# A change to a kernel

A Trainium2 kernel in raw Bass. Each change is traced through the code before it is run; then its result is given, and at the end why.

## The inputs

From the reference program:

~~~python
kernel_name = 'mk_metaformer_d2_conv_nchw768_r4_c6d681'
~~~

The reference program's inputs, by name, type and shape:

~~~text
x: float32 [8, 192, 32, 32]
L0_conv_proj_w: float32 [192, 192, 3, 3]
L0_conv_proj_b: float32 [192]
L0_conv_off_w: float32 [18, 192, 3, 3]
L0_conv_off_b: float32 [18]
L0_conv_mask_w: float32 [9, 192, 3, 3]
L0_conv_mask_b: float32 [9]
L0_conv_gamma: float32 [192]
L0_conv_beta: float32 [192]
L0_ffn_router_w: float32 [16, 192]
L0_ffn_w1: float32 [192, 3072]
L0_ffn_w2: float32 [3072, 192]
L1_conv_qkv_w: float32 [192, 192]
L1_conv_temp: float32 [12, 1]
L1_conv_out_w: float32 [192, 192]
L1_conv_out_b: float32 [192]
L1_ffn_router_w: float32 [192, 8]
L1_ffn_w_gate: float32 [8, 192, 192]
L1_ffn_w_up: float32 [8, 192, 192]
L1_ffn_w_down: float32 [8, 192, 192]
L1_ffn_ws_gate: float32 [192, 768]
L1_ffn_ws_up: float32 [192, 768]
L1_ffn_ws_down: float32 [768, 192]
L1_ffn_sg_w: float32 [192, 1]
L1_ffn_sg_b: float32 [1]
~~~

## The kernel

This version passes the check below. Parts that the changes do not touch are left out, as marked.

~~~python
from contextlib import ExitStack
import concourse.bass as bass
from concourse import mybir
import numpy as np
ALU = mybir.AluOpType
ACT = mybir.ActivationFunctionType
AX = mybir.AxisListType
F32 = mybir.dt.float32
F16 = mybir.dt.float16
I32 = mybir.dt.int32
P = 128
NIMG, H, W, C = 8, 32, 32, 192
CA, CB = 128, 64
NTOK = NIMG * H * W
T = NTOK // P
TI = T // NIMG
ROWS = P // W
HP = H + 2
K9 = 9
NOM = 27
FRONT = W + 1
MAXOFF = float(H // 4)
CONV_K = K9 * C
CONV_M = -(-CONV_K // P)
E0, E1 = 16, 8
# ... lines 26 to 29 left out
CHUNK = 512
TC = CHUNK // P
NCHUNK = NTOK // CHUNK
HEADS, DH = 12, 16
LG = 16
HALF_UP = 2 * 192
SLOT_CHUNKS = (2 * NTOK + E1 * (CHUNK - 1)) // CHUNK
ROW = 2 * C
class Count:
    def __init__(self, eng, sem):
        self.eng, self.sem, self.n = eng, sem, 0
    def mark(self, ins):
        ins.then_inc(self.sem, 1)
        self.n = self.n + 1
    def wait(self):
        self.eng.wait_ge(self.sem, self.n)
    def link(self, ins):
        self.mark(ins)
        self.wait()
# ... lines 49 to 56 left out
    def sb(self, name, shape, dt=F32):
        return self.ctx.enter_context(self.nc.sbuf_tensor(f"{self.tag}_{name}", shape, dt))
    def ps(self, name, shape=(P, 512), dt=F32):
        return self.ctx.enter_context(self.nc.psum_tensor(f"{self.tag}_{name}", list(shape), dt))
    def sem(self, name):
        sem = self.nc.alloc_semaphore(f"{self.tag}_{name}")
        USED.append(sem)
        return sem
def bc(ap, n):
    return ap.unsqueeze(2).to_broadcast([ap.shape[0], ap.shape[1], n])
def at(t, n=1):
    return bass.ds(t, n)
# ... lines 69 to 81 left out
    ch.link(dve.scalar_tensor_tensor(out=var, in0=tmp, scalar=0.25, in1=var,
                                     op0=ALU.mult, op1=ALU.add))
def stage_offsets(nc, io, X, xn, st, ident, om, bias, grid, table):
    with ExitStack() as ctx:
        k = Kit(nc, ctx, "off")
        mean, rstd, tmp = (k.sb(n, [P, 2, TI]) for n in ("mean", "rstd", "tmp"))
        RING = 4
# ... lines 89 to 95 left out
        zero = k.sb("zero", [FRONT, 4 * C])
# ... lines 97 to 102 left out
        s_var, s_sd, s_xd = k.sem("variance_ready"), k.sem("std_ready"), k.sem("tile_normalised")
        s_tab = [k.sem(f"table_written{u}") for u in range(2)]
        s_border, s_next = k.sem("table_border"), k.sem("next_stage_loaded")
        s_tp, s_hi, s_lo = k.sem("transposed"), k.sem("hi_ready"), k.sem("lo_ready")
        s_shift, s_shift_hi = k.sem("shifted"), k.sem("hi_shifted")
# ... lines 108 to 166 left out
            def reciprocal(g, u):
                dve.wait_ge(s_sd, g + 1)
                nc.vector.reciprocal(rstd[:, u], rstd[:, u]).then_inc(s_ch, 1)
                dve.wait_ge(s_ch, (g + 1) * LINKS)
# ... lines 171 to 302 left out
        self.nc, self.om, self.bias, self.grid, self.wts, self.idx = k.nc, om, bias, grid, wts, idx
# ... lines 304 to 318 left out
        fl, om, grid = self.fl[:, cols], self.om[:, t0:t1, :], self.grid[:, :, cols]
# ... lines 320 to 340 left out
        ch.link(v.scalar_tensor_tensor(out=t, in0=f["by"], scalar=float(W), in1=f["bx"], op0=ALU.mult, op1=ALU.add))
# ... lines 342 to 371 left out
        s_conv, s_y, s_sum, s_zero, s_sums = k.sem("conv_done"), k.sem("y_ready"), k.sem("y_summed"), k.sem("sum_zeroed"), k.sem("sums")
# ... lines 373 to 375 left out
        rows = lambda m: min(P, CONV_K - m * P)
# ... lines 377 to 534 left out
        par = k.sb("par", [P, 3, C])
        mean, var, scale, shift = (k.sb(n, [P, 1, C]) for n in ("mean", "var", "scale", "shift"))
        s_in, s_ch, s_var, s_sd = k.sem("loaded"), k.sem("dve_chain"), k.sem("variance_ready"), k.sem("std_ready")
# ... lines 538 to 619 left out
        self.s_in = [k.sem(f"piece_loaded{i}") for i in range(self.NB)]
# ... lines 621 to 642 left out
def stage_route(nc, io, tag, X, st, xh, xl, xb, comb_t, ident, eps, router, nexp, topk, parts, halves, shared_bias=None):
    with ExitStack() as ctx:
        k = Kit(nc, ctx, tag)
        RING = 4
        NR = router.shape[1]
        mean, rstd, tmp = k.sb("mean", [P, T]), k.sb("rstd", [P, T]), k.sb("tmp", [P, T])
        xd = k.sb("xd", [P, RING, C])
        RSCALE = 64.0
        rf = k.sb("rf", [P, 2, NR])
        rs = k.sb("rs", [P, 2, 2, NR], F16)
        prob = k.sb("prob", [P, T, LG])
        rest = k.sb("rest", [P, T, LG])
        top = k.sb("top", [P, T, 8])
        red = k.sb("red", [P, T])
        sgb = k.sb("sgb", [P, 1])
        comb = rest
# ... lines 659 to 662 left out
        ps_l = k.ps("logits", [P, T * 2 * LG])
        s_w, s_ch = k.sem("router_loaded"), k.sem("dve_chain")
        s_var, s_sd, s_xd = k.sem("variance_ready"), k.sem("std_ready"), k.sem("tile_normalised")
        s_tp, s_hi, s_lo, s_log = k.sem("transposed"), k.sem("hi_ready"), k.sem("lo_ready"), k.sem("logits_ready")
        s_comb, s_ct, s_cc, s_st = k.sem("comb_ready"), k.sem("comb_turned"), k.sem("comb_copied"), k.sem("comb_stored")
        s_rs, s_part = k.sem("router_split"), k.sem("lo_logits_copied")
        s_sub, s_exp, s_sgb = k.sem("logits_shifted"), k.sem("exp_done"), k.sem("bias_loaded")
# ... lines 670 to 689 left out
        def _(dve):
# ... lines 691 to 719 left out
            lg = ps_l[:].rearrange("p (t c) -> p t c", c=2 * LG)
# ... lines 721 to 758 left out
        def _(act):
# ... lines 760 to 769 left out
            lg = ps_l[:].rearrange("p (t c) -> p t c", c=2 * LG)
# ... lines 771 to 779 left out
        def _(pe):
# ... lines 781 to 785 left out
            def logits(t):
                pe.wait_ge(s_lo, RING + t + 1)
                out = ps_l[:, at(t * 2 * LG, 2 * NR)]
                ra, rb = (rs[:, b].rearrange("p s e -> p (s e)") for b in range(2))
                nc.tensor.matmul(out, xh[:, at(t * P, P)], ra, start=True, stop=False)
                nc.tensor.matmul(out, xl[:, at(t * P, P)], ra, start=False, stop=False)
                nc.tensor.matmul(out, xb[:, at(t * P, P)], rb, start=False, stop=True).then_inc(s_log, 1)
# ... lines 793 to 809 left out
def stage_ffn(nc, tag, X, xh, xl, xb, comb_t, up, gate, down, loads, func, st=None, out=None):
    with ExitStack() as ctx:
# ... lines 812 to 922 left out
        def _(dve):
            v = nc.vector
            def scale(i, m):
# ... lines 926 to 940 left out
            def low(b, n):
                dve.wait_ge(s_hh, b + 1)
                v.tensor_tensor(hl[:, n % HB], hf[:, n % HB], hh[:, n % HB], ALU.subtract).then_inc(s_hl, 1)
# ... lines 944 to 947 left out
            with dve.Fori(0, NCHUNK) as i:
# ... lines 949 to 959 left out
                if st is not None:
                    dve.wait_ge(s_acc, TC + (i + 1) * TC)
                    for j in range(TC):
                        v.bn_stats(st[:, at(i * TC + j), :], X[:, at(i * TC + j), :])
            dve.wait_ge(s_hl, 1 + NCHUNK * NH + SKEW - 1)
class Plan:
# ... lines 966 to 974 stand in the diff
PHASE_A = NCHUNK // 2
REGION = NTOK + CHUNK
K_ROUTED = PHASE_A * NSH
K_LAST = K_ROUTED + 2 * SLOT_CHUNKS
HRING = 4
XBUF = 4
class Hidden:
    def __init__(self, phase, chunk, par, n, k, res, buf=0):
        self.phase, self.chunk, self.par, self.n, self.k, self.res = phase, chunk, par, n, k, res % HRING
# ... lines 984 to 986 left out
    def later(self, d):
        per = 2 if self.routed else NSH
        n, over = (self.n + d) % per, (self.n + d) // per
        chunk, phase, buf = self.chunk + over, self.phase, self.buf + over
        if over and isinstance(chunk, int) and chunk == (PHASE_A, SLOT_CHUNKS, NCHUNK)[phase]:
            if phase == 2:
                return None
            phase, chunk, buf = phase + 1, (0, PHASE_A)[phase], 0
        return Hidden(phase, chunk, (self.par + over) % 2, n, self.k + d, self.res + d, buf)
def walk_hidden(eng, step, group=None):
    def shared(phase, chunk, par, k):
        for n in range(NSH):
            step(Hidden(phase, chunk, par, n, k + n, par * NSH + n if phase == 0 else 2 + (1 - par) * NSH + n))
# ... lines 1000 to 1011 stand in the diff
        if group is not None:
            group(XBUF * g, XBUF + 1)
        for u in range(XBUF):
# ... lines 1015 to 1019 left out
    with eng.Fori(0, PHASE_A // 2 - 1) as g:
        for u in range(2):
            shared(2, 2 * g + u + PHASE_A, 1 - u, (2 * g + u) * NSH + K_LAST)
    for i in range(NCHUNK - 2, NCHUNK):
        shared(2, i, 1 - i % 2, (i - PHASE_A) * NSH + K_LAST)
# ... lines 1025 to 1061 stand in the diff
        SIDE = 2 * C
        side_logits = [o[0][:, SIDE:SIDE + TI * NR] for o in ps_o]
        side_rank = [o[1][:, SIDE:SIDE + TI * E1 + E1] for o in ps_o]
        s_in, s_ch, s_plan = k.sem("loaded"), k.sem("setup_chain"), k.sem("plan_chain")
        s_var, s_sd, s_nb, s_rs = k.sem("variance_ready"), k.sem("std_ready"), k.sem("bias_ready"), k.sem("router_split")
        s_set, s_zero, s_clear = k.sem("triangle_set"), k.sem("zero_row_set"), k.sem("first_rows_cleared")
        s_gate, s_up, s_act = k.sem("gate_ready"), k.sem("up_ready"), k.sem("activated")
        s_hf, s_hh, s_hl, s_used = k.sem("hidden_ready"), k.sem("hi_ready"), k.sem("lo_ready"), k.sem("hidden_used")
# ... lines 1070 to 1078 stand in the diff
        s_got = [k.sem(f"gathered{i}") for i in range(GR)]
# ... lines 1080 to 1090 stand in the diff
            sp.sem_inc(s_used, HRING)
            sp.sem_inc(s_acc, 2)
            sp.sem_inc(s_yc, 2)
# ... lines 1094 to 1096 left out
            sp.dma_start(rf[:, 0], router[0:CA]).then_inc(s_in, 16)
            sp.dma_start(rf[0:CB, 1], router[CA:C]).then_inc(s_in, 16)
            sp.dma_start(rf[CB:P, 1], router[CA:C]).then_inc(s_in, 16)
# ... lines 1100 to 1105 stand in the diff
                sp.dma_start(xrow[q * CHUNK:(q + 1) * CHUNK].rearrange("(t p) c -> p t c", p=P),
                             row[:, TC * q % RR:TC * q % RR + TC, :]).then_inc(s_rst, 16)
                sp.wait_ge(s_rst, 16 * (q + 1))
                if q > 1:
                    sp.wait_ge(s_xt[q % 2], 48 * (q // 2))
                for a, dst in enumerate((xh, xb, xl)):
                    sp.dma_start_transpose(dst[:, q * CHUNK:(q + 1) * CHUNK].unsqueeze(1),
                                           xrow[q * CHUNK:(q + 1) * CHUNK, a * P:(a + 1) * P]).then_inc(s_xt[q % 2], 16)
# ... lines 1114 to 1116 left out
            def turned(r, u):
                for a in range(3):
                    sp.dma_start_transpose(xr[:, u, a, :].unsqueeze(1),
                                           xs[at(r, CHUNK), a * P:(a + 1) * P]).then_inc(s_xr[u], 16)
            def keep(c, u):
                sp.wait_ge(s_yc, 2 + c + 1)
                sp.dma_start(ys[at(c * CHUNK, CHUNK)].rearrange("(t p) c -> p t c", p=P),
                             yst[:, u].rearrange("p (t c) -> p t c", c=C)).then_inc(s_ys[u], 16)
# ... lines 1125 to 1127 left out
            sp.wait_ge(s_zero, 1)
            sp.wait_ge(s_tab, 1)
            ends = nc.values_load_multi_w_load_instructions(
# ... lines 1131 to 1137 stand in the diff
            rows = chunk_rows(0, 2 * XBUF)
            for c in range(XBUF):
                turned(rows[c], c)
            for c in range(XBUF):
                reload(c, c, rows[c + XBUF])
                if c > 0:
                    keep(c - 1, (c - 1) % 2)
            with sp.Fori(1, SLOT_CHUNKS // XBUF - 1) as g:
                rows = chunk_rows(XBUF * g + XBUF, XBUF)
# ... lines 1147 to 1150 left out
            rows = chunk_rows(c0 + XBUF, SLOT_CHUNKS - c0 - XBUF)
# ... lines 1152 to 1155 left out
            for i in range(NCHUNK):
                sp.wait_ge(s_acc, 2 + i + 1)
                sp.wait_ge(s_cb, (i + 1) * TC)
                sp.dma_start(out[i * CHUNK:(i + 1) * CHUNK].rearrange("(t p) c -> p t c", p=P),
                             X[:, i * TC:(i + 1) * TC, :]).then_inc(s_out, 16)
# ... lines 1161 to 1167 stand in the diff
            nc.gpsimd.affine_select(out=lower[:], in_=lower[:], compare_op=ALU.is_gt, fill=0.0, base=0,
                                    pattern=[[1, P]], channel_multiplier=-1).then_inc(s_set, 1)
            for t in range(T):
                if t % TI == 0:
                    pool.wait_ge(s_slot, t // TI + 1)
# ... lines 1173 to 1181 stand in the diff
                if t >= GR:
                    pool.wait_ge(s_cb, t - GR + 1)
# ... lines 1184 to 1190 stand in the diff
                wa_h, wa_l, wbb, wbl = gu
                x_h, x_l, x_b = x
                cols = at(off, P)
# ... lines 1194 to 1198 left out
            def logits(g, par, begin=False):
                for sem in s_xt:
                    pe.wait_ge(sem, 48 * (g + 1))
                for j in range(TI):
                    o, cols = side_logits[par][:, j * NR:(j + 1) * NR], at((g * TI + j) * P, P)
                    terms = [(x, rs[:, b, s]) for x, b in ((xh, 0), (xl, 0), (xb, 1)) for s in range(2)]
                    for m, (x, r) in enumerate(terms):
                        last = nc.tensor.matmul(o, x[:, cols], r, start=(begin and j == 0 and m == 0),
                                                stop=(m == len(terms) - 1), skip_group_check=True)
                last.then_inc(s_log, 1)
            def ranks(g, par, begin=False):
                pe.wait_ge(s_mask, g + 1)
                nc.tensor.matmul(side_rank[par][:, 0:TI * E1], lower[:], mask[:].rearrange("p t e -> p (t e)"),
                                 start=begin, stop=False, skip_group_check=True)
                for j in range(TI):
                    n = TI - j
                    last = nc.tensor.matmul(side_rank[par][:, (j + 1) * E1:], ones[:],
                                            mask[:, j, :].unsqueeze(1).to_broadcast([P, n, E1]),
                                            start=False, stop=(j == TI - 1), skip_group_check=True)
                last.then_inc(s_rank, 1)
# ... lines 1219 to 1222 left out
            def hidden(b, e=None):
# ... lines 1224 to 1232 left out
                if b.n == 0:
                    pe.wait_ge(s_xr[b.buf], (b.chunk - b.buf) * (48 // XBUF) + 48)
# ... lines 1235 to 1238 left out
            def down(b):
                pe.wait_ge(s_hl, b.k + 1)
                if b.n == 0:
                    if b.routed:
                        pe.wait_ge(s_acc, 2 + PHASE_A - 1 + b.par)
                        pe.wait_ge(s_yc, b.chunk + 1)
                    else:
                        if b.phase == 2:
                            pe.wait_ge(s_yc, 2 + SLOT_CHUNKS - b.par)
                        if b.phase == 0:
                            pe.wait_ge(s_slot, b.chunk + 1)
                        pe.wait_ge(s_acc, b.chunk + 1)
# ... lines 1251 to 1263 left out
            def step(b):
                ahead = b.later(2)
                if ahead is not None and ahead.routed:
                    if not b.routed and ahead.n == 0:
                        pe.wait_ge(s_tab, 1)
                        load_experts(0, 1)
                    hidden(ahead, experts[0][b.buf + 1 if b.routed else 0])
                elif ahead is not None:
# ... lines 1272 to 1283 stand in the diff
            for n in range(2):
                hidden(Hidden(0, 0, 0, n, n, n))
            ranks(0, 0, True)
            walk_hidden(pe, step, load_experts)
        @block.scalar
        def _(act):
# ... lines 1290 to 1309 stand in the diff
                r = slice(0, CB if b.narrow else P)
                nc.scalar.activation(hg[r, b.n % 2], ps_g[b.n % 2][r, :], ACT.Silu).then_inc(s_act, 1)
            def high(b):
# ... lines 1313 to 1315 left out
                nc.scalar.activation(hh[r, b.res], hf[r, b.res], ACT.Copy).then_inc(s_hh, 1)
# ... lines 1317 to 1322 left out
            def step(b):
                for f, d in ((activate, 2), (high, 1)):
# ... lines 1325 to 1340 stand in the diff
            high(first[0])
            walk_hidden(act, step)
        @block.vector
        def _(dve):
# ... lines 1345 to 1351 stand in the diff
            dve.sem_inc(s_rs, 1)
            dve.wait_ge(s_sd, 1)
            ch.link(v.reciprocal(plan.rstd[:], plan.rstd[:]))
            ch.link(v.scalar_tensor_tensor(out=plan.nbias[:], in0=plan.mean[:], scalar=-1.0, in1=plan.rstd[:],
# ... lines 1356 to 1424 stand in the diff
                lc.link(v.tensor_copy(part[:], whole[:]))
                lc.link(v.tensor_tensor(full[:, 0], part[:], full[:, 0], ALU.is_lt))
                lc.link(v.tensor_tensor(full[:, 0], full[:, 0], part[:], ALU.add))
                lc.link(v.tensor_tensor(pair[:], before[:], full[:].to_broadcast([P, E1, E1]), ALU.mult))
                lc.link(v.tensor_reduce(first[:], pair[:], AX.X, ALU.add))
                lc.link(v.tensor_tensor(last_of[:, 0], first[:], full[:, 0], ALU.add))
# ... lines 1431 to 1459 stand in the diff
                    dve.wait_ge(s_up, (b.k + 1, K_ROUTED + b.chunk + 1, b.k + 1 - SLOT_CHUNKS)[b.phase])
                if b.narrow:
                    v.tensor_tensor(hf[0:CB, b.res], ps_g[1][CB:P, :], hg[0:CB, 1], ALU.mult).then_inc(s_hf, 1)
                else:
                    v.tensor_tensor(hf[:, b.res], ps_u[b.n % 2][:], hg[:, b.n % 2], ALU.mult).then_inc(s_hf, 1)
            def low(b):
                dve.wait_ge(s_hh, b.k + 1)
                if b.narrow:
                    v.tensor_tensor(hh[CB:P, b.res], hf[0:CB, b.res], hh[0:CB, b.res], ALU.subtract).then_inc(s_hl, 1)
                else:
                    v.tensor_tensor(hl[:, b.res], hf[:, b.res], hh[:, b.res], ALU.subtract).then_inc(s_hl, 1)
# ... lines 1471 to 1479 left out
                last.then_inc(s_acc, 1)
            def add_routed(b, j):
# ... lines 1482 to 1491 stand in the diff
                if ahead is not None:
                    mult(ahead)
# ... lines 1494 to 1504 stand in the diff
                    if b.n == 4:
                        place(b.chunk + AHEAD_ROUTE, 1 - b.par)
                if b.phase == 2:
                    if b.n == 0:
                        dve.wait_ge(s_acc, 2 + b.chunk)
                    for j in TILES_AT[b.n]:
                        add_routed(b, j)
# ... lines 1512 to 1518 stand in the diff
                mult(b)
            low(first_two[0])
            place(0, 0)
            walk_hidden(dve, step)
            dve.wait_ge(s_hl, K_LAST + PHASE_A * NSH)
            dve.wait_ge(s_acc, 2 + NCHUNK)
def stage_attention(nc, io, X, st, ident, spare, parts, halves):
    with ExitStack() as ctx:
        k = Kit(nc, ctx, "att")
        RING, HALF = 4, CHUNK
        N = H * W
        HT = TI * HEADS
        mean, rstd, tmp = k.sb("mean", [P, T]), k.sb("rstd", [P, T]), k.sb("tmp", [P, T])
        xd = k.sb("xd", [P, TI, C])
# ... lines 1533 to 1542 left out
        red = k.sb("red", [P, TI])
# ... lines 1544 to 1546 left out
        ps_q = [[k.ps(f"q{h}{b}") for b in "ab"] for h in range(2)]
# ... lines 1548 to 1551 left out
        s_in, s_ch0, s_ch = k.sem("loaded"), k.sem("setup_chain"), k.sem("dve_chain")
        s_var, s_sd, s_xd = k.sem("variance_ready"), k.sem("std_ready"), k.sem("tile_normalised")
        s_turn, s_xt, s_q, s_w = k.sem("half_turned"), k.sem("half_copied"), k.sem("qkv_half"), k.sem("w_half_kept")
        s_r, s_s, s_sub, s_exp = k.sem("norms_ready"), k.sem("head_sums"), k.sem("logits_shifted"), k.sem("exp_done")
# ... lines 1556 to 1583 left out
        def _(dve):
# ... lines 1585 to 1605 left out
            def softmax(g, ch):
                dve.wait_ge(s_s, 1 + g + 1)
                lg = ps_s[:, 0:HT].rearrange("p (t h) -> p t h", h=HEADS)
# ... lines 1609 to 1619 left out
            def values(g, u, ch):
                dve.wait_ge(s_o, 1 + 4 * g)
                for h in range(2):
                    dve.wait_ge(s_sum, 1 + 2 * g + h + 1)
                    cols = slice(h * HALF, (h + 1) * HALF)
                    for b in range(2):
                        r = slice(0, ROWSB[b])
                        v.tensor_tensor(val[r, b, cols], w[r, u, b, cols], pib[r, h, b], ALU.mult)
                        last = v.scalar_tensor_tensor(out=scr[r, b], in0=w2[r, u, b, cols], scalar=1.0, in1=pib[r, h, b],
                                                      op0=ALU.mult, op1=ALU.mult, accum_out=dot[r, b, h:h + 1])
                    last.then_inc(s_vh, 1)
                    dve.wait_ge(s_vh, 2 * g + h + 1)
                a, s = att[:, :, 0], att[:, :, 1]
                ch.link(v.tensor_tensor(a, dot[:, :, 0], dot[:, :, 1], ALU.add))
                ch.link(v.scalar_tensor_tensor(out=s, in0=psum_pi[:, :, 0], scalar=1e-8, in1=psum_pi[:, :, 1],
                                               op0=ALU.add, op1=ALU.add))
                ch.link(v.reciprocal(s, s))
                ch.link(v.tensor_tensor(a, a, s, ALU.mult))
                ch.link(v.tensor_scalar(a, a, 1.0, None, ALU.add))
                ch.link(v.reciprocal(a, a))
                for b in range(2):
                    r = slice(0, ROWSB[b])
                    last = v.tensor_scalar(wos[r, b], wo[r, b], att[r, b, 0:1], -1.0, ALU.mult, ALU.mult)
                ch.link(last)
                dve.sem_inc(s_fold, 1)
# ... lines 1645 to 1677 left out
        def _(act):
# ... lines 1679 to 1700 left out
            def exp(g):
                act.wait_ge(s_sub, 1 + g + 1)
                nc.scalar.activation(z[:], z[:], ACT.Exp).then_inc(s_exp, 1)
# ... lines 1704 to 1800 left out
def program(nc, io, out):
    table = nc.dram_tensor("corner_table", (NTOK + FRONT, 4 * C), F32, kind="Internal").ap()
    USED.clear()
    with ExitStack() as ctx:
        k = Kit(nc, ctx, "all")
        X = k.sb("x", [P, T, C])
# ... lines 1807 to 1811 left out
        with ExitStack() as early:
            ke = Kit(nc, early, "early")
            bias = ke.sb("bias", [P, 1, NOM])
            xn, free = Y[:, 0:2 * TI, :], Y[:, 2 * TI:, :].rearrange("p t c -> p (t c)")
            n_om, n_grid = T * NOM, 3 * T * K9
            om = free[:, 0:n_om].rearrange("p (t o) -> p t o", o=NOM)
# ... lines 1818 to 1838 left out
        with ExitStack() as ffn:
# ... lines 1840 to 1850 left out
            xs = nc.dram_tensor("slot_rows", (E1 * REGION, ROW), F16, kind="Internal").ap()
# ... lines 1852 to 1866 left out
def layouts(i):
# ... lines 1868 to 1876 left out
    shared = np.concatenate([sg, su], 2)
    return {
# ... lines 1879 to 1893 left out
        "headmask": f((np.arange(C)[:, None] // DH == np.arange(HEADS)).astype(np.float32)),
        "router1": f(np.concatenate([ar["L1_ffn_router_w"], ar["L1_ffn_sg_w"]], 1)),
# ... lines 1896 to 1901 stand in the diff
        "wsd": f(ar["L1_ffn_ws_down"]),
    }
def kernel(**inputs):
# ... lines 1905 to 1908 left out
    io = {n[3:]: nc.dram_tensor(n, a.shape, mybir.dt.from_np(a.dtype), kind="ExternalInput").ap()
# ... lines 1910 to 1912 left out
    got = run_bass_kernel_spmd(nc, [arrays], core_ids=[0]).results[0]["out"]
    return np.ascontiguousarray(got.reshape(NIMG, H * W, C).transpose(0, 2, 1)).reshape(NIMG, C, H, W)
~~~

## The check

Each version is built for the chip and then run in the instruction-level simulator with its race detector on. The run must end, and the outputs must be finite and agree with the reference within bounds. A version can fail by a data race, a semaphore race, a deadlock, NaN or inf, wrong values, a read of memory that it has not written, or a refusal by the build. The simulator fills memory that was never written with NaN and refuses most reads of bytes that still belong to an earlier tile. The race detector takes semaphore waits and drains, with what follows from them, as order. Queue order serves between TensorE's matmuls and transposes, except in the row-tile case below; on another engine it does not order a compute instruction's write after an earlier compute instruction's read, whatever the distance. It also counts as data races, when nothing orders them, two engines on one PSUM bank and 32-partition quadrant, reads included; two matmuls from different row tiles of one tiling mode into one bank and quadrant; and two Pool instructions in which different Q7 cores both read or both write the same 16 partitions, the cores being counted from each operand's start partition. A wait on an engine's compute instruction covers its earlier compute instructions. Most reads of SBUF or PSUM bytes last written under another tensor's name are refused, padding included.

## Change 1, to the kernel above

~~~diff
--- before.py
+++ after.py
@@ -966,9 +966,8 @@
     def __init__(self, k):
         self.mean, self.rstd, self.nbias = (k.sb(n, [P, T]) for n in ("mean", "rstd", "nbias"))
         self.alpha = k.sb("alpha", [P, T])
-        self.gate = [k.sb(f"gate_{n}", [P, T]) for n in "ab"]
-        self.slot = [k.sb(f"slot_{n}", [P, T], I32) for n in "ab"]
-        self.result = [k.sb(f"result_{n}", [P, T], I32) for n in "ab"]
+        self.gate = k.sb("gates", [P, 2, T])
+        self.slot, self.result = (k.sb(n, [P, 2, T], I32) for n in ("slots", "results"))
         self.ends = k.sb("region_ends", [P, E1], I32)
         self.expert, self.rows = (k.sb(n, [P, SLOT_CHUNKS], I32) for n in ("chunk_expert", "chunk_rows"))
 NSH = HID1S // P
@@ -1000,12 +999,7 @@
     def routed(chunk, buf):
         for n in range(2):
             step(Hidden(1, chunk, buf % 2, n, K_ROUTED + chunk * 2 + n, buf % 2 * 2 + n, buf))
-    for i in range(2):
-        shared(0, i, i, i * NSH)
-    with eng.Fori(1, PHASE_A // 2 - 1) as g:
-        for u in range(2):
-            shared(0, 2 * g + u, u, (2 * g + u) * NSH)
-    for i in range(PHASE_A - 2, PHASE_A):
+    for i in range(PHASE_A):
         shared(0, i, i % 2, i * NSH)
     whole = SLOT_CHUNKS // XBUF * XBUF
     with eng.Fori(0, SLOT_CHUNKS // XBUF) as g:
@@ -1025,37 +1019,42 @@
 def stage_moe(nc, io, X, st, xh, xl, xb, plan, gu, down_r, down_s, xrow, xs, ys, out):
     with ExitStack() as ctx:
         k = Kit(nc, ctx, "moe")
-        XR, RR, GR = 4, 2 * TI, 8
+        XR, RR, GR = TI, 3 * TI, 8
         NR = E1 + 1
         RSCALE = 64.0
         hf = k.sb("hf", [P, HRING, CHUNK])
         hg = k.sb("hg", [P, 2, CHUNK])
         hh = k.sb("hh", [P, HRING, CHUNK], F16)
         hl = k.sb("hl", [P, HRING, CHUNK], F16)
-        xr = k.sb("xr", [P, XBUF, 3, CHUNK], F16)
-        xd = k.sb("xd", [P, XR, C])
+        ring = k.sb("ring", [P, RR * ROW], F16)
+        xr = ring[:, 0:XBUF * 3 * CHUNK].rearrange("p (b a n) -> p b a n", b=XBUF, a=3)
         yst = k.sb("y", [P, 2, TC * C])
-        zero = yst[:, 0].bitcast(F16)[:, 0:ROW]
-        row = xr[:].rearrange("p b a n -> p (b a n)").rearrange("p (r c) -> p r c", r=RR)
-        got = xr[:].rearrange("p b a n -> p (b a n)").bitcast(F32).rearrange("p (r s c) -> p r s c", r=GR, s=2)
+        xd = yst[:].rearrange("p u c -> p (u c)").rearrange("p (r c) -> p r c", r=XR)
+        zero = k.sb("zero_row", [P, 1, ROW], F16)
+        row = ring[:].rearrange("p (r c) -> p r c", r=RR)
+        got = ring[:, 0:GR * 4 * C].bitcast(F32).rearrange("p (r s c) -> p r s c", r=GR, s=2)
         rf, rs = k.sb("rf", [P, 2, NR]), k.sb("rs", [P, 2, 2, NR], F16)
         sgb, tmp = k.sb("sgb", [P, 1]), k.sb("tmp", [P, T])
-        NFILL = 8 - 2
-        prob, rest = k.sb("prob", [P, TI, LG]), k.sb("rest", [P, TI, LG])
-        ex, top, fill = k.sb("ex", [P, TI, NR]), k.sb("top", [P, TI, 8]), k.sb("fill", [P, 1, NFILL])
+        order = k.sb("order", [P, 1, E1])
+        pick, placed = k.sb("pick", [P, 2, TI, E1]), k.sb("placed", [P, 2, TI, E1])
+        left, seen = k.sb("left", [P, TI, E1]), k.sb("seen", [P, TI, E1])
+        best, rank_of = k.sb("best", [P, 2, TI]), k.sb("rank_of", [P, TI])
+        score, half = k.sb("score", [P, 2, TI]), k.sb("half", [P, 2, TI])
         mask = k.sb("mask", [P, TI, E1], F16)
         lower, ones = k.sb("lower", [P, P], F16), k.sb("ones", [P, P], F16)
-        comb, run, sel = (k.sb(n, [P, TI, E1]) for n in ("comb", "run", "sel"))
-        red, om, big, both = (k.sb(n, [P, TI]) for n in ("red", "om", "big", "both"))
-        base, base0 = k.sb("base", [P, 1, E1]), k.sb("base0", [P, 1, E1])
+        run, slot_f = k.sb("run", [P, 1, TI, E1]), k.sb("slot_f", [P, 2, TI])
+        rest = k.sb("rest", [P, 1, TI])
+        base, base0 = k.sb("base", [P, 2, E1]), k.sb("base0", [P, 1, E1])
         before, count = k.sb("before", [P, E1, E1]), k.sb("count", [P, SLOT_CHUNKS, 1])
         full, whole, part = k.sb("full", [P, 1, E1]), k.sb("whole", [P, E1], I32), k.sb("part", [P, E1])
         pair, first, last_of = k.sb("pair", [P, E1, E1]), k.sb("first", [P, E1]), k.sb("last_of", [P, 1, E1])
-        passed, over = (k.sb(n, [P, SLOT_CHUNKS, E1 - 1]) for n in ("passed", "over"))
+        listed = SLOT_CHUNKS * (E1 - 1)
+        passed, over = (yst[:, 1, i * listed:(i + 1) * listed].rearrange("p (c e) -> p c e", e=E1 - 1) for i in range(2))
+        moved = yst[:, 1, 0:T * E1].rearrange("p (t e) -> p t e", e=E1)
         owner, local = k.sb("owner", [P, SLOT_CHUNKS]), k.sb("local", [P, SLOT_CHUNKS])
         taken, shift, move = k.sb("taken", [P, 1, E1]), k.sb("shift", [P, E1]), k.sb("move", [P, 1, E1])
         final = k.sb("final", [P, 1])
-        moved, rank1, shifted = k.sb("moved", [P, T, E1]), k.sb("rank1", [P, T, 1]), k.sb("shifted", [P, T])
+        rank1, shifted = k.sb("rank1", [P, T, 1]), k.sb("shifted", [P, T])
         ps_g = [k.ps(f"gate{i}") for i in range(2)]
         ps_u = [k.ps(f"up{i}") for i in range(2)]
         ps_o = [[k.ps(f"out{u}{b}") for b in range(2)] for u in range(2)]
@@ -1070,9 +1069,8 @@
         s_acc, s_yc = k.sem("shared_added"), k.sem("routed_copied")
         s_xd, s_rhi, s_row = k.sem("row_normalised"), k.sem("row_hi"), k.sem("row_ready")
         s_rst, s_xt = k.sem("rows_stored"), [k.sem(f"rows_turned{i}") for i in range(2)]
-        s_log, s_sub, s_exp = k.sem("logits_ready"), k.sem("logits_shifted"), k.sem("exp_done")
+        s_log, s_sub, s_tanh = k.sem("logits_ready"), k.sem("scores_ready"), k.sem("tanh_done")
         s_mask, s_rank, s_slot, s_tab = k.sem("mask_ready"), k.sem("ranks_ready"), k.sem("slots_ready"), k.sem("chunks_listed")
-        s_where = k.sem("results_placed")
         s_sc = [k.sem(f"scattered{i}") for i in range(RR)]
         s_xr = [k.sem(f"slots_turned{i}") for i in range(XBUF)]
         s_ys = [k.sem(f"routed_stored{i}") for i in range(2)]
@@ -1080,11 +1078,12 @@
         s_ca, s_cb, s_out = k.sem("first_added"), k.sem("second_added"), k.sem("stored")
         block = ctx.enter_context(nc.Block())
         TILES_AT = ((0, 1), (2, 3), (4,), (5, 6), (7,), ())
+        ROWS_AT = {0: range(0, TI // 2), 2: range(TI // 2, TI)}
         AHEAD_ROWS, AHEAD_ROUTE = 2, 1
         def rows_in(b):
-            return b.phase == 0 and (not isinstance(b.chunk, int) or b.chunk + AHEAD_ROWS < NIMG)
+            return b.phase == 0 and b.chunk + AHEAD_ROWS < NIMG
         def routes_in(b):
-            return b.phase == 0 and (not isinstance(b.chunk, int) or b.chunk + AHEAD_ROUTE < NIMG)
+            return b.phase == 0 and b.chunk + AHEAD_ROUTE < NIMG
         @block.sync
         def _(sp):
             sp.sem_inc(s_hf, 2)
@@ -1100,6 +1099,7 @@
             sp.dma_start(sgb[:], io["sg_b"].to_broadcast([P, 1])).then_inc(s_in, 16)
             sp.dma_start(before[:].rearrange("p a b -> p (a b)"), io["before"].to_broadcast([P, E1 * E1])).then_inc(s_in, 16)
             sp.dma_start(count[:, :, 0], io["count"].to_broadcast([P, SLOT_CHUNKS])).then_inc(s_in, 16)
+            sp.dma_start(order[:, 0], io["order"].to_broadcast([P, E1])).then_inc(s_in, 16)
             sp.dma_start(base0[:, 0], io["region"].to_broadcast([P, E1])).then_inc(s_in, 16)
             for q in range(NCHUNK):
                 sp.wait_ge(s_row, TC * (q + 1))
@@ -1131,7 +1131,7 @@
                 plan.ends[0:1, :], engines=(mybir.EngineType.SP,), min_val=0, max_val=E1 * REGION - CHUNK)[1]
             for r in ends:
                 sp.dma_start(xs[at(r, CHUNK)].rearrange("(p t) c -> p t c", p=P),
-                             zero.unsqueeze(1).to_broadcast([P, TC, ROW])).then_inc(s_clear, 16)
+                             zero[:].to_broadcast([P, TC, ROW])).then_inc(s_clear, 16)
             sp.wait_ge(s_clear, 16 * E1)
             for i, sem in enumerate(s_sc):
                 sp.wait_ge(sem, 32 * (T // RR))
@@ -1161,7 +1161,7 @@
             sp.wait_ge(s_out, 16 * NCHUNK)
         @block.gpsimd
         def _(pool):
-            nc.gpsimd.memset(zero, 0.0).then_inc(s_zero, 1)
+            nc.gpsimd.memset(zero[:], 0.0).then_inc(s_zero, 1)
             nc.gpsimd.memset(ones[:], 1.0).then_inc(s_set, 1)
             nc.gpsimd.memset(lower[:], 1.0).then_inc(s_set, 1)
             pool.wait_ge(s_set, 2)
@@ -1173,9 +1173,9 @@
                 pool.wait_ge(s_row, t + 1)
                 for ab in range(2):
                     nc.gpsimd.indirect_dma_start(
-                        out=xs, out_offset=bass.IndirectOffsetOnAxis(ap=plan.slot[ab][:, t:t + 1], axis=0),
+                        out=xs, out_offset=bass.IndirectOffsetOnAxis(ap=plan.slot[:, ab, t:t + 1], axis=0),
                         in_=row[:, t % RR, :], in_offset=None).then_inc(s_sc[t % RR], 16)
-            pool.wait_ge(s_where, 1)
+            pool.wait_ge(s_tab, 1)
             for u in range(2):
                 pool.wait_ge(s_ys[u], 1 + 16 * ((SLOT_CHUNKS + 1 - u) // 2))
             for t in range(T):
@@ -1184,7 +1184,7 @@
                 for ab in range(2):
                     nc.gpsimd.indirect_dma_start(
                         out=got[:, t % GR, ab, :], out_offset=None, in_=ys,
-                        in_offset=bass.IndirectOffsetOnAxis(ap=plan.result[ab][:, t:t + 1], axis=0)).then_inc(s_got[t % GR], 16)
+                        in_offset=bass.IndirectOffsetOnAxis(ap=plan.result[:, ab, t:t + 1], axis=0)).then_inc(s_got[t % GR], 16)
         @block.tensor
         def _(pe):
             def product(ps, off, x):
@@ -1272,12 +1272,11 @@
                     hidden(ahead)
                 down(b)
                 if routes_in(b):
-                    first = isinstance(b.chunk, int) and b.chunk == 0
                     if b.n == 1:
                         pe.wait_ge(s_acc, 2 + b.chunk)
-                        logits(b.chunk + AHEAD_ROUTE, 1 - b.par, first)
+                        logits(b.chunk + AHEAD_ROUTE, 1 - b.par, b.chunk == 0)
                     if b.n == 3:
-                        ranks(b.chunk + AHEAD_ROUTE, 1 - b.par, first)
+                        ranks(b.chunk + AHEAD_ROUTE, 1 - b.par, b.chunk == 0)
             pe.wait_ge(s_rs, 1)
             logits(0, 0, True)
             pe.wait_ge(s_set, 3)
@@ -1290,20 +1289,23 @@
             act.wait_ge(s_var, 1)
             nc.scalar.activation(plan.rstd[:], plan.rstd[:], ACT.Sqrt).then_inc(s_sd, 1)
             act.wait_ge(s_nb, 1)
-            def rows(t, slots, js, scattered=None):
+            def rows(g, js):
+                t, u = g * TI + js[0], (g * TI + js[0]) % RR
+                if t >= XR:
+                    act.wait_ge(s_row, t - XR + len(js))
                 for j in js:
-                    if not isinstance(t, int) or t + j >= XR:
-                        act.wait_ge(s_row, t + j - XR + 1)
-                    nc.scalar.activation(xd[:, j % XR, :], X[:, at(t + j), :].rearrange("p o c -> p (o c)"), ACT.Identity,
-                                         bias=plan.nbias[:, at(t + j)], scale=plan.rstd[:, at(t + j)]).then_inc(s_xd, 1)
-                for j in js:
-                    act.wait_ge(s_xd, t + j + 1)
-                    if scattered is not None:
-                        act.wait_ge(s_sc[slots + j], scattered)
-                    nc.scalar.activation(row[:, slots + j, 0:C], xd[:, j % XR, :], ACT.Copy).then_inc(s_rhi, 1)
-            def exp(g):
+                    nc.scalar.activation(xd[:, j], X[:, g * TI + j, :], ACT.Identity,
+                                         bias=plan.nbias[:, g * TI + j:g * TI + j + 1],
+                                         scale=plan.rstd[:, g * TI + j:g * TI + j + 1]).then_inc(s_xd, 1)
+                act.wait_ge(s_xd, t + len(js))
+                if t >= RR:
+                    for j in range(len(js)):
+                        act.wait_ge(s_sc[u + j], 32 * (t // RR))
+                nc.scalar.activation(row[:, u:u + len(js), 0:C], xd[:, js[0]:js[0] + len(js)],
+                                     ACT.Copy).then_inc(s_rhi, len(js))
+            def tanh(g):
                 act.wait_ge(s_sub, g + 1)
-                nc.scalar.activation(ex[:], prob[:, :, 0:NR], ACT.Exp, scale=1 / RSCALE).then_inc(s_exp, 1)
+                nc.scalar.activation(half[:], score[:], ACT.Tanh, scale=0.5 / RSCALE).then_inc(s_tanh, 1)
             def activate(b):
                 act.wait_ge(s_gate, b.k + 1)
                 act.wait_ge(s_hf, b.k + 1)
@@ -1325,16 +1327,16 @@
                     ahead = b.later(d)
                     if ahead is not None:
                         f(ahead)
-                if rows_in(b):
-                    rows((b.chunk + AHEAD_ROWS) * TI, b.par * TI, TILES_AT[b.n], (b.chunk - b.par) * 16 + 32)
+                if rows_in(b) and b.n in ROWS_AT:
+                    rows(b.chunk + AHEAD_ROWS, ROWS_AT[b.n])
                 if routes_in(b) and b.n == 3:
-                    exp(b.chunk + AHEAD_ROUTE)
+                    tanh(b.chunk + AHEAD_ROUTE)
                 if b.routed and b.n == 1:
                     keep(b.chunk, b.par)
             for g in range(AHEAD_ROWS):
-                for j in range(0, TI, 2):
-                    rows(g * TI, g * TI, (j, j + 1))
-            exp(0)
+                for js in ROWS_AT.values():
+                    rows(g, js)
+            tanh(0)
             first = [Hidden(0, 0, 0, n, n, n) for n in range(2)]
             for b in first:
                 activate(b)
@@ -1345,7 +1347,7 @@
             v, ch = nc.vector, Count(dve, s_ch)
             finish_stats(v, ch, st, plan.mean[:], plan.rstd[:], tmp[:], 1e-5)
             dve.sem_inc(s_var, 1)
-            dve.wait_ge(s_in, 112)
+            dve.wait_ge(s_in, 128)
             ch.link(v.tensor_scalar(rf[:], rf[:], RSCALE, None, ALU.mult))
             ch.link(v.tensor_copy(rs[:, :, 0], rf[:]))
             ch.link(v.tensor_tensor(rs[:, :, 1], rf[:], rs[:, :, 0], ALU.subtract))
@@ -1356,69 +1358,52 @@
                                            op0=ALU.mult, op1=ALU.mult))
             dve.sem_inc(s_nb, 1)
             v.tensor_scalar(sgb[:], sgb[:], RSCALE, None, ALU.mult)
-            v.tensor_copy(base[:], base0[:])
-            for i in range(NFILL):
-                v.memset(fill[:, :, i:i + 1], 2.0 + i)
-                last = v.memset(prob[:, :, NR + i:NR + i + 1], 2.0 + i)
-            ch.link(last)
-            def row_low(t, slots, js):
-                for j in js:
-                    dve.wait_ge(s_rhi, t + j + 1)
-                    r, x = row[:, slots + j], xd[:, j % XR]
-                    v.tensor_tensor(r[:, C:C + CB], x[:, CA:C], r[:, CA:C], ALU.subtract)
-                    v.tensor_tensor(r[:, C + CB:ROW], x[:, 0:CA], r[:, 0:CA], ALU.subtract).then_inc(s_row, 1)
-            CHOOSE, PLACE = 5, 18
+            ch.link(v.tensor_copy(base[:, 0:1], base0[:]))
+            def row_low(g, js):
+                t, n = g * TI + js[0], len(js)
+                dve.wait_ge(s_rhi, t + n)
+                r, x = row[:, t % RR:t % RR + n], xd[:, js[0]:js[0] + n]
+                v.tensor_tensor(r[:, :, C:C + CB], x[:, :, CA:C], r[:, :, CA:C], ALU.subtract)
+                v.tensor_tensor(r[:, :, C + CB:ROW], x[:, :, 0:CA], r[:, :, 0:CA], ALU.subtract).then_inc(s_row, n)
+            pc = Count(dve, s_plan)
+            def first_max(x, m, out):
+                pc.link(v.tensor_reduce(m, x, AX.X, ALU.max))
+                pc.link(v.tensor_tensor(seen[:], x, bc(m, E1), ALU.is_equal))
+                pc.link(v.tensor_tensor(seen[:], seen[:], order[:].to_broadcast([P, TI, E1]), ALU.mult))
+                pc.link(v.tensor_reduce(rank_of[:], seen[:], AX.X, ALU.max))
+                pc.link(v.tensor_tensor(out, seen[:], bc(rank_of[:], E1), ALU.is_equal))
             def choose(g, par):
-                pc = Count(dve, s_plan)
-                pc.n = g * (CHOOSE + PLACE)
                 dve.wait_ge(s_log, g + 1)
                 lg = side_logits[par].rearrange("p (t e) -> p t e", e=NR)
-                pc.link(v.tensor_reduce(red[:], lg[:, :, 0:E1], AX.X, ALU.max))
-                pc.link(v.tensor_tensor(prob[:, :, 0:E1], lg[:, :, 0:E1], bc(red[:], E1), ALU.subtract))
-                v.tensor_scalar(prob[:, :, E1], lg[:, :, E1], -1.0, sgb[:, 0:1], ALU.mult, ALU.subtract)
-                for j in range(TI):
-                    last = v.max(top[:, j, :], prob[:, j, 0:E1])
-                pc.link(last)
-                pc.link(v.tensor_copy(top[:, :, 2:8], fill[:].to_broadcast([P, TI, NFILL])))
-                dve.sem_inc(s_sub, 1)
-                for j in range(TI):
-                    last = v.match_replace(rest[:, j, 0:NR + NFILL], top[:, j, :], prob[:, j, 0:NR + NFILL], 1.0)
-                pc.link(last)
-                v.tensor_scalar(mask[:], rest[:, :, 0:E1], 0.0, None, ALU.is_gt).then_inc(s_mask, 1)
+                v.tensor_scalar(score[:, 1], lg[:, :, E1], sgb[:, 0:1], None, ALU.add)
+                first_max(lg[:, :, 0:E1], best[:, 0], pick[:, 0])
+                pc.link(v.scalar_tensor_tensor(out=left[:], in0=pick[:, 0], scalar=-1e30, in1=lg[:, :, 0:E1],
+                                               op0=ALU.mult, op1=ALU.add))
+                first_max(left[:], best[:, 1], pick[:, 1])
+                v.tensor_tensor(mask[:], pick[:, 0], pick[:, 1], ALU.add).then_inc(s_mask, 1)
+                v.tensor_tensor(score[:, 0], best[:, 0], best[:, 1], ALU.subtract).then_inc(s_sub, 1)
             def place(g, par):
-                pc = Count(dve, s_plan)
-                pc.n = g * (CHOOSE + PLACE) + CHOOSE
-                tiles = at(g * TI, TI)
-                dve.wait_ge(s_exp, g + 1)
-                dve.wait_ge(s_mask, g + 1)
-                pc.link(v.tensor_tensor(comb[:], ex[:, :, 0:E1], mask[:], ALU.mult))
-                pc.link(v.tensor_reduce(red[:], comb[:], AX.X, ALU.add))
-                pc.link(v.reciprocal(red[:], red[:]))
-                pc.link(v.tensor_scalar(om[:], ex[:, :, E1], 1.0, None, ALU.add))
-                pc.link(v.reciprocal(plan.alpha[:, tiles], om[:]))
-                pc.link(v.tensor_scalar(om[:], plan.alpha[:, tiles], -1.0, 1.0, ALU.mult, ALU.add))
-                pc.link(v.tensor_tensor(red[:], red[:], om[:], ALU.mult))
-                pc.link(v.tensor_tensor(comb[:], comb[:], bc(red[:], E1), ALU.mult))
+                tiles = slice(g * TI, (g + 1) * TI)
                 dve.wait_ge(s_rank, g + 1)
                 rank = side_rank[par][:, 0:TI * E1].rearrange("p (t e) -> p t e", e=E1)
-                pc.link(v.tensor_tensor(run[:], rank, base[:].to_broadcast([P, TI, E1]), ALU.add))
-                v.tensor_tensor(base[:, 0], side_rank[par][:, TI * E1:], base[:, 0], ALU.add)
-                pc.link(v.tensor_tensor(run[:], run[:], mask[:], ALU.mult))
-                pc.link(v.tensor_reduce(big[:], run[:], AX.X, ALU.max))
-                pc.link(v.tensor_reduce(both[:], run[:], AX.X, ALU.add))
-                pc.link(v.tensor_tensor(sel[:], run[:], bc(big[:], E1), ALU.is_equal))
-                pc.link(v.tensor_tensor(sel[:], sel[:], comb[:], ALU.mult))
-                pc.link(v.tensor_reduce(plan.gate[0][:, tiles], sel[:], AX.X, ALU.add))
-                pc.link(v.tensor_tensor(sel[:], comb[:], sel[:], ALU.subtract))
-                pc.link(v.tensor_reduce(plan.gate[1][:, tiles], sel[:], AX.X, ALU.add))
-                pc.link(v.tensor_tensor(both[:], both[:], big[:], ALU.subtract))
-                v.tensor_scalar(plan.slot[0][:, tiles], big[:], 1.0, None, ALU.subtract)
-                v.tensor_scalar(plan.slot[1][:, tiles], both[:], 1.0, None, ALU.subtract).then_inc(s_slot, 1)
+                now, after = base[:, g % 2:g % 2 + 1], base[:, 1 - g % 2]
+                v.tensor_tensor(run[:, 0], rank, now.to_broadcast([P, TI, E1]), ALU.add)
+                pc.link(v.tensor_tensor(after, side_rank[par][:, TI * E1:], now[:, 0], ALU.add))
+                pc.link(v.tensor_tensor(placed[:], pick[:], run[:].to_broadcast([P, 2, TI, E1]), ALU.mult))
+                pc.link(v.tensor_reduce(slot_f[:], placed[:], AX.X, ALU.add))
+                v.tensor_scalar(plan.slot[:, :, tiles], slot_f[:], 1.0, None, ALU.subtract).then_inc(s_slot, 1)
+                dve.wait_ge(s_tanh, g + 1)
+                v.tensor_scalar(plan.gate[:, 0, tiles], half[:, 0], 0.5, 0.5, ALU.mult, ALU.add)
+                v.tensor_scalar(plan.gate[:, 1, tiles], half[:, 0], -0.5, 0.5, ALU.mult, ALU.add)
+                v.tensor_scalar(plan.alpha[:, tiles], half[:, 1], 0.5, 0.5, ALU.mult, ALU.add)
+                pc.link(v.tensor_scalar(rest[:, 0], half[:, 1], -0.5, 0.5, ALU.mult, ALU.add))
+                pc.link(v.tensor_tensor(plan.gate[:, :, tiles], plan.gate[:, :, tiles],
+                                        rest[:].to_broadcast([P, 2, TI]), ALU.mult))
             def list_chunks():
                 dve.wait_ge(s_slot, NIMG)
                 lc = Count(dve, s_ch)
                 lc.n = ch.n
-                lc.link(v.tensor_tensor(taken[:], base[:], base0[:], ALU.subtract))
+                lc.link(v.tensor_tensor(taken[:], base[:, 0:1], base0[:], ALU.subtract))
                 v.tensor_scalar(plan.ends[:], base[:, 0], 1.0, None, ALU.subtract)
                 lc.link(v.tensor_scalar(full[:], taken[:], 1.0 / CHUNK, None, ALU.mult))
                 lc.link(v.tensor_copy(whole[:], full[:, 0]))
@@ -1431,29 +1416,28 @@
                 lc.link(v.tensor_scalar(final[:], last_of[:, 0, E1 - 1:E1], 1.0, None, ALU.subtract))
                 lc.link(v.tensor_scalar(count[:, :, 0], count[:, :, 0], final[:, 0:1], None, ALU.min))
                 wide = [P, SLOT_CHUNKS, E1 - 1]
-                lc.link(v.tensor_tensor(passed[:], last_of[:, :, 0:E1 - 1].to_broadcast(wide),
+                lc.link(v.tensor_tensor(passed, last_of[:, :, 0:E1 - 1].to_broadcast(wide),
                                         count[:].to_broadcast(wide), ALU.is_le))
-                lc.link(v.tensor_tensor(over[:], passed[:], full[:, :, 0:E1 - 1].to_broadcast(wide), ALU.mult))
-                lc.link(v.tensor_reduce(owner[:], passed[:], AX.X, ALU.add))
-                lc.link(v.tensor_reduce(local[:], over[:], AX.X, ALU.add))
+                lc.link(v.tensor_tensor(over, passed, full[:, :, 0:E1 - 1].to_broadcast(wide), ALU.mult))
+                lc.link(v.tensor_reduce(owner[:], passed, AX.X, ALU.add))
+                lc.link(v.tensor_reduce(local[:], over, AX.X, ALU.add))
                 lc.link(v.tensor_tensor(local[:], count[:, :, 0], local[:], ALU.subtract))
                 lc.link(v.tensor_scalar(local[:], local[:], float(CHUNK), None, ALU.mult))
                 lc.link(v.tensor_scalar(plan.expert[:], owner[:], float(C), None, ALU.mult))
                 lc.link(v.scalar_tensor_tensor(out=plan.rows[:], in0=owner[:], scalar=float(REGION), in1=local[:],
                                                op0=ALU.mult, op1=ALU.add))
-                dve.sem_inc(s_tab, 1)
                 lc.link(v.scalar_tensor_tensor(out=shift[:], in0=first[:], scalar=float(CHUNK), in1=base0[:, 0],
                                                op0=ALU.mult, op1=ALU.subtract))
                 v.tensor_copy(move[:, 0, 0:1], shift[:, 0:1])
                 lc.link(v.tensor_tensor(move[:, 0, 1:E1], shift[:, 1:E1], shift[:, 0:E1 - 1], ALU.subtract))
                 each = [P, T, E1]
                 for ab in range(2):
-                    lc.link(v.tensor_scalar(rank1[:, :, 0], plan.slot[ab][:], 1.0, None, ALU.add))
-                    lc.link(v.tensor_tensor(moved[:], base0[:].to_broadcast(each), rank1[:].to_broadcast(each), ALU.is_le))
-                    lc.link(v.tensor_tensor(moved[:], moved[:], move[:].to_broadcast(each), ALU.mult))
-                    lc.link(v.tensor_reduce(shifted[:], moved[:], AX.X, ALU.add))
-                    lc.link(v.tensor_tensor(plan.result[ab][:], rank1[:, :, 0], shifted[:], ALU.add))
-                dve.sem_inc(s_where, 1)
+                    lc.link(v.tensor_scalar(rank1[:, :, 0], plan.slot[:, ab], 1.0, None, ALU.add))
+                    lc.link(v.tensor_tensor(moved, base0[:].to_broadcast(each), rank1[:].to_broadcast(each), ALU.is_le))
+                    lc.link(v.tensor_tensor(moved, moved, move[:].to_broadcast(each), ALU.mult))
+                    lc.link(v.tensor_reduce(shifted[:], moved, AX.X, ALU.add))
+                    lc.link(v.tensor_tensor(plan.result[:, ab], rank1[:, :, 0], shifted[:], ALU.add))
+                dve.sem_inc(s_tab, 1)
             def mult(b):
                 dve.wait_ge(s_act, b.k + 1)
                 if not b.narrow:
@@ -1482,10 +1466,10 @@
                 t = (b.chunk - PHASE_A) * TI + j
                 x = X[:, at(t), :].rearrange("p o c -> p (o c)")
                 dve.wait_ge(s_got[j], 32 * (b.chunk - PHASE_A + 1))
-                v.scalar_tensor_tensor(out=x, in0=got[:, j, 0, :], scalar=plan.gate[0][:, at(t)], in1=x,
+                v.scalar_tensor_tensor(out=x, in0=got[:, j, 0, :], scalar=plan.gate[:, 0, at(t)], in1=x,
                                        op0=ALU.mult, op1=ALU.add).then_inc(s_ca, 1)
                 dve.wait_ge(s_ca, t + 1)
-                v.scalar_tensor_tensor(out=x, in0=got[:, j, 1, :], scalar=plan.gate[1][:, at(t)], in1=x,
+                v.scalar_tensor_tensor(out=x, in0=got[:, j, 1, :], scalar=plan.gate[:, 1, at(t)], in1=x,
                                        op0=ALU.mult, op1=ALU.add).then_inc(s_cb, 1)
             def step(b):
                 ahead = b.later(2)
@@ -1494,11 +1478,10 @@
                 ahead = b.later(1)
                 if ahead is not None:
                     low(ahead)
-                if rows_in(b) and b.n > 0:
-                    row_low((b.chunk + AHEAD_ROWS) * TI, b.par * TI, TILES_AT[b.n - 1])
-                if b.phase == 0 and isinstance(b.chunk, int):
-                    if b.chunk == PHASE_A - 1 and b.n == 0:
-                        list_chunks()
+                if rows_in(b) and b.n - 1 in ROWS_AT:
+                    row_low(b.chunk + AHEAD_ROWS, ROWS_AT[b.n - 1])
+                if b.phase == 0 and b.chunk == PHASE_A - 1 and b.n == 0:
+                    list_chunks()
                 if routes_in(b):
                     if b.n == 2:
                         choose(b.chunk + AHEAD_ROUTE, 1 - b.par)
@@ -1512,7 +1495,8 @@
                 if not b.routed and b.n == NSH - 1:
                     add_shared(b)
             for g in range(AHEAD_ROWS):
-                row_low(g * TI, g * TI, range(TI))
+                for js in ROWS_AT.values():
+                    row_low(g, js)
             choose(0, 0)
             first_two = [Hidden(0, 0, 0, n, n, n) for n in range(2)]
             for b in first_two:
@@ -1896,6 +1880,7 @@
         "sg_b": f(ar["L1_ffn_sg_b"].reshape(1, 1)),
         "w_gu": f(np.concatenate([routed.reshape(C, E1 * HALF_UP), shared.reshape(C, 2 * HID1S)], 1)),
         "w_down_r": f(ar["L1_ffn_w_down"].transpose(1, 0, 2).reshape(C, E1 * C)),
+        "order": f(np.arange(E1, 0, -1).astype(np.float32).reshape(1, E1)),
         "region": f((np.arange(E1) * REGION + 1).astype(np.float32).reshape(1, E1)),
         "before": f((np.arange(E1)[None, :] < np.arange(E1)[:, None]).astype(np.float32).reshape(1, E1 * E1)),
         "count": f(np.arange(SLOT_CHUNKS, dtype=np.float32).reshape(1, SLOT_CHUNKS)),
~~~

### Trace

1. Hunks in order.
- Plan: `gate`, `slot`, `result` become single [P, 2, T] tensors.
- `walk_hidden`: phase 0 is fully unrolled, so `b.chunk` is always an int there.
- `stage_moe` buffers: XR = 8, RR = 24. A 24-slot `ring` holds `row`, `xr` and `got`. `xd`, `passed`, `over` and `moved` move into `yst`; `zero` gets its own tensor. Routing scratch is replaced.
- Semaphores: `s_exp` becomes `s_tanh`, `s_where` goes, and `s_sc` has 24 members.
- SP: one more load (`order`); the clear reads `zero[:]`.
- Pool: the new index slices, and `s_tab` in place of `s_where`.
- PE: `begin` is `b.chunk == 0`.
- ACT: `rows` works on half groups; `tanh` replaces `exp`.
- DVE: wait of 128, half-group `row_low`, new `choose` and `place`, and `s_tab` moved to the end of `list_chunks`. The host adds "order".

2. Constants: NTOK = 8192, T = 64, TI = 8, TC = 4, NCHUNK = 16, PHASE_A = 8, ROW = 384. SLOT_CHUNKS = (16384 + 4088) // 512 = 39.

3. Do the aliases fit? `ring` has 24·384 = 9216 fp16. `xr` takes 4·3·512 = 6144 and `got` takes 8·768 = 6144, both inside. `yst` has 1536 fp32, and `xd` takes 8·192 = 1536. `listed` = 39·7 = 273, two of them are 546, and `moved` is 512, against 768 in `yst[:, 1]`. All fit.

4. Is `xd` overwritten too early? At t = 8, ACT waits `s_row` ≥ 8 − 8 + 4 = 4. `row_low` adds 4 on its second subtraction for tiles 0 to 3, and had itself waited for `s_rhi`, so ACT's own copy is finished too. At t = 60 the wait is 56, which tiles 52 to 55 complete. The increment is by 4, on a compute instruction. The Trainium skill's overview states that compute semaphores step by 1, yet nothing printed shows the builder enforcing it; this stays a small risk.

5. Do `passed` and `moved` collide with `xd`? `list_chunks` runs at chunk 7, n = 0. The last `row_low` is at chunk 5, n = 3, and it waited for ACT's copy. `dve.wait_ge(s_slot, NIMG)` is met by a DVE instruction of `place(7)`, later on that engine, so it covers those reads.

6. Routing scratch. `first_max` links all five operations. `order` holds 8 down to 1, so the maximum picks the lowest index among ties, and `seen` is positive there. `left` subtracts 1e30 at the pick. Gate 0 is 0.5·tanh(d/2) + 0.5, the softmax over two, then multiplied by 1 − alpha; that agrees algebraically with the old form. `score` is rewritten only after `place(g-1)` waited for `s_tanh`; `mask` only after `s_rank`.

7. `base` alternates: g = 0 reads half 0 and writes half 1, g = 7 reads half 1 and writes half 0. The final value is in `base[:, 0]`, which `list_chunks` uses. The `run` write has no link, but the next link covers it, as a wait on a compute instruction covers earlier compute instructions of the engine.

8. PSUM banks: does PE's next `down` meet DVE reading the side columns? For phase 0, `pe.wait_ge(s_slot, b.chunk + 1)` comes first, and `s_slot` is raised after every logits and rank read of that group. Covered.

9. Loads: seven loads gave 112; eight give 128, and the wait is 128. `order` is loaded before use.

10. Reuse of row slots by ACT. At g = 3, t = 24, u = 0, ACT waits `s_sc[0..3]` ≥ 32·1, which both scatters of tiles 0 to 3 supply. At g = 6, t = 48, u = 0, it waits 64, from tiles 0 and 24. At g = 7, second half, t = 60, u = 12, the wait is again 64. The xrow store of the old tiles is finished too, since a scatter needs `s_slot`, which needs logits, which needs `s_xt`, raised after SP waited on `s_rst`. This place holds.

11. End of the ring: does SP wait for every scatter? Scatters run over t in 0..63 and add 32 to `s_sc[t % RR]` per tile. With RR = 24, slots 0 to 15 are used three times (0, 24, 48 for slot 0; 15, 39, 63 for slot 15), ending at 96. Slots 16 to 23 are used twice, ending at 64. The unchanged line is `sp.wait_ge(sem, 32 * (T // RR))`, and T // RR = 64 // 24 = 2, hence 64 everywhere. Before, RR = 16 gave 64 // 16 = 4 and 128, exact. So the 32 scatters of tiles 48 to 63 are not waited for.

12. Does another wait cover them? SP also waits `s_zero`, `s_tab` and `s_clear`. `s_tab` follows `s_slot` ≥ 8, which only lets the scatters of tiles 56 to 63 begin; it shows nothing of their end. ACT's largest `s_sc` wait is 64, for tiles 24 to 39. Pool's later waits are `s_tab`, `s_ys` and `s_cb`, all on Pool itself. `rows = chunk_rows(0, 2 * XBUF)` stands right after SP's loop, and then `turned(rows[c], c)` is issued.

13. Consequence: `turned` reads `xs[at(r, CHUNK)]`, where the scatters of tiles 48 to 63 may still be writing. It also writes `xr[:, u]`. Elements 0 to 6143 of `ring` are exactly row slots 0 to 15, which those same scatters read as `row[:, t % RR, :]`. The skill's DMA page says two DMAs are not ordered, even on one engine, and that the full completion count is what shows landed data. Here that count is 96 and SP asks for 64. The SBUF overlap is static: a write with an unordered earlier read.

14. Remaining places. The later gathers into `got` follow the `s_ys` counts. `zero` is set by Pool and SP waits `s_zero`. PE's expert loading still waits on `s_tab`, now raised later, with no cycle, as `list_chunks` depends only on `s_slot`. No deadlock appears, and every wait asks for no more than is raised.

15. Weighing: the short `s_sc` wait leaves 16 tiles of scatters unordered against the slot transposes, in DRAM `xs` and in the SBUF `ring`. The missing order exists on every schedule, so the race detector should report it, ahead of any wrong values. Step 4's increment is a lesser doubt. The forecast is a data race.

Verdict before the run: it fails with a data race (chance of passing: 4 in 100).

### Result

The version failed with a data race.

~~~text
RaceCondition: Single-core race (core 0)
WRITE(moe_ring) without proper synchronization with prior op READ(moe_ring) that updates moe_scattered0 to 96, but this WRITE only waited on moe_scattered0 >= 64 since its last clear or decrement (512 increments before that are not counted). Both are SDMA packets (numbered per (queue, engine) ring, over the whole run, in the order their producers registered them): prior is packets on SWDGE queue 0 (qPoolDynamic) engines 0,1,2,3,4,5,6,7,8,9,10,11,12,13,14,15 (#673 on engine 0); current is packets on HWDGE queue of SP (qSPDynamicHW) engines 0,1,2,3,4,5,6,7,8,9,10,11,12,13,14,15 (#460 on engine 0 [cut]
Prior Instruction I-10412 :  PL DMACopy out=[dt.float16@slot_rows_set:[[384, 69632], [1, 384]]] in=[dt.float16@moe_ring_set:[[9216, 128], [1, 384]], dt.int32@w1_slots_set+112:[[128, 128], [1, 1]], R[Pool_last_index_10410]] queue=qPoolDynamic mode=Copy oob_is_err=True cce_op=AluOpType.bypass single_packet=False ant_dge_precooked=False  update:S[moe_scattered0]+=16
Current Instruction I-9615 :  SP DmaTransposeAnt out=[dt.float16@moe_ring_set:[[9216, 128], [1, 1], [1, 512]]] in=[dt.float16@slot_rows_set:R[SP_tmp_9613][[384, 512], [1, 128]]] tile_src_rows=16 tile_src_cols=128  update:S[moe_slots_turned0]+=16
~~~

## Trying a fix

Step 11 of the trace found this fault. The message's prior op, the SWDGE scatter reading `moe_ring`, brings `moe_scattered0` to 96, while the SP transpose writing `moe_ring` waited for 64 only. The repair has to ask slot `i` for 32 times its own number of tiles: 96 for slots 0 to 15, 64 for 16 to 23.

~~~diff
--- before.py
+++ after.py
@@ -1135,5 +1135,5 @@
             sp.wait_ge(s_clear, 16 * E1)
             for i, sem in enumerate(s_sc):
-                sp.wait_ge(sem, 32 * (T // RR))
+                sp.wait_ge(sem, 32 * ((T - i + RR - 1) // RR))
             rows = chunk_rows(0, 2 * XBUF)
             for c in range(XBUF):
~~~

For slot i the count is (87 - i) // 24, so 3 up to i = 15 and 2 from i = 16, and every scatter is ended before a transpose reads `xs` or writes the ring. The waits equal what Pool raises, and Pool's scatters wait for nothing that SP issues behind these waits, so no deadlock follows. The remaining risk is a fault that this race hid, in the new aliases of `yst` or in the moved `s_tab`; the trace found none there. Chance of passing: 77 in 100.

The patched version passed the check.

The run confirms that the per-slot counts end the race and that no other fault shows in this check; the patched version was not run on a chip. The patch cures the fault: each slot's wait equals what its tiles raise, so it adds no order beyond the need and gives up no part of the change. ACT's `32 * (t // RR)` counts only earlier rounds and needs no mending. No run tested the other hunks alone.

## Why change 1 failed

The rule is that a drain which relies on each slot's own semaphore has to ask it for that slot's own final count. The unchanged line `sp.wait_ge(sem, 32 * (T // RR))` asks all slots for one count, which is right only while `RR` divides `T`. Before the change `RR` was 16, every slot served four tiles, and the drain was exact.

A chip is exposed too: the DMA page of the Trainium skill gives the full completion count as the order between DMAs. Rows could be scattered from overwritten bytes, or `xs` transposed before its rows land.

The trace in hindsight. The verdict before the run was right, and steps 11 and 13 decided it. Step 10 holds as well: at t = 60 the wait is 32·(60 // 24) = 64, which is the count of the two earlier rounds of that slot.

Step 4 says "this stays a small risk" of the increment by 4. The patched version keeps `then_inc(s_row, n)` and passes, which settles the doubt for the build and the simulator, not for a chip.

The `xs` half of step 13 rests on the same missing wait; the message names only the ring.

To carry over. When a ring's slot count changes, recount each slot's final semaphore value and compare it with every drain wait: a floor division such as `T // RR` is exact only while the slot count divides the number of tiles.
